# A change to a kernel

A Trainium2 kernel in raw Bass. Each change is traced through the code before it is run; then its result is given, and at the end why.

## The inputs

From the reference program:

~~~python
kernel_name = 'mk_flamingo_gated_d1_seqx_r8_543a25'
~~~

The reference program's inputs, by name, type and shape:

~~~text
x: float32 [128, 64, 128]
ctx_1024: float32 [128, 64, 128]
mask_BxSxS2_bk1: bool [128, 64, 64]
g_xattn: float32 [1]
g_ffn: float32 [1]
L0_xattn_Wq: float32 [128, 128]
L0_xattn_bq: float32 [128]
L0_xattn_Wk: float32 [128, 128]
L0_xattn_bk: float32 [128]
L0_xattn_Wv: float32 [128, 128]
L0_xattn_bv: float32 [128]
L0_ffn_gate_w: float32 [8, 128]
L0_ffn_w1: float32 [8, 128, 128]
L0_ffn_w2: float32 [8, 128, 128]
L0_ffn_w3: float32 [8, 128, 128]
L0_ffn_sw1: float32 [128, 128]
L0_ffn_sw2: float32 [128, 128]
L0_ffn_sw3: float32 [128, 128]
L0_ffn_expert_bias: float32 [8]
~~~

## The kernel

This version passes the check below. Parts that the changes do not touch are left out, as marked.

~~~python
from contextlib import ExitStack
import numpy as np
import concourse.bass as bass
from concourse import mybir
F32 = mybir.dt.float32
F32R = mybir.dt.float32r
U8 = mybir.dt.uint8
U32 = mybir.dt.uint32
I32 = mybir.dt.int32
ALU = mybir.AluOpType
ACT = mybir.ActivationFunctionType
X = mybir.AxisListType.X
P = 128
BATCHES, SEQ, DIM = 128, 64, 128
EXPERTS, TOP_K = 8, 2
TOKENS = BATCHES * SEQ
TILE = P
TILES = 4
GROUP = TILES * TILE
GROUPS = TOKENS // GROUP
ALL_TILES = GROUPS * TILES
PAIR = TILE // SEQ
EPS = 1e-5
SCALE = float(np.float32(1.0) / np.sqrt(np.float32(DIM)))
MASKED = -1e9
FAR = -3e38
PAIRS = EXPERTS * (EXPERTS - 1) // 2
REGION = TOKENS
RECORD = 264
X_AT, S_AT, Q_AT, ID_AT = DIM, 2 * DIM, 2 * DIM + 2, 2 * DIM + 4
# ... lines 31 to 37 stand in the diff
NOWHERE = TOKENS
ROUND = float(3 * 2 ** 22 * TILE)
WCOLS = 3 * DIM
# ... lines 41 to 62 stand in the diff
def slot_count(q):
    return sum(in_quad(k) for k in range(q % SLOTS, q + 1, SLOTS))
def build(nc, x, ctx_t, mask, w_qk, w_v, b_qk, bv_row, bias_row, gates, w_exp, w_sh, out):
    stack = ExitStack()
    with stack:
        def sb(name, shape, dt=F32):
            return stack.enter_context(nc.sbuf_tensor(name, shape, dt))
        def sem(name):
            return stack.enter_context(nc.semaphore(name))
        def ring(name, n, shape, dt=F32):
            whole = sb(name, [P, n] + shape, dt)
            return [whole[:, i] for i in range(n)]
        scratch = nc.dram_tensor("scratch", (PAIRS * REGION + TILE, RECORD), F32, kind="Internal").ap()
        heads = scratch[:PAIRS * REGION].rearrange("(c r) k -> r c k", c=PAIRS)
        rec = sb("rec", [P, ALL_TILES, RECORD])
        nT2 = ring("nT2", 2, [GROUP])
        w = sb("w", [P, EXPERTS, WCOLS])
# ... lines 80 to 84 left out
        bqk, bv, bv_hi, bv_parts = sb("bqk", [P, 2]), sb("bv", [2, DIM]), sb("bv_hi", [2, DIM], F32R), sb("bv_parts", [2, DIM], F32R)
        bias_all = sb("bias_all", [P, EXPERTS])
        gate_in, gate_t = sb("gate_in", [P, 2]), sb("gate_t", [P, 2])
# ... lines 88 to 96 stand in the diff
        first_of = sb("first_of", [P, 6])
        nowhere = sb("nowhere", [P, 4], U32)
        blank = sb("blank", [P, RECORD])
        masked = sb("masked", [P, TILES, SEQ])
        mask_sb = sb("mask_sb", [P, ALL_TILES, SEQ], U8)
        ctx_in = ring("ctx_in", 4, [GROUP])
        stats1, stats2, moments1, moments2 = (sb(n, [P, ALL_TILES, k]) for n, k in (("stats1", 6), ("stats2", 6), ("moments1", 2), ("moments2", 2)))
        var1, var2, rstd1, rstd2, nbias1, nbias2 = (sb(n, [P, ALL_TILES]) for n in ("var1", "var2", "rstd1", "rstd2", "nbias1", "nbias2"))
        nT = ring("nT", 2, [GROUP])
        kT, vals = ring("kT", 2, [GROUP]), ring("vals", 3, [TILES, DIM])
# ... lines 107 to 121 stand in the diff
        whole, tiles_of, ends, early_tiles = (sb(n, [P, PAIRS]) for n in ("whole", "tiles_of", "ends", "early_tiles"))
        le, own_cat, own_facts = sb("le", [P, PAIRS + 1]), sb("own_cat", [P, PAIRS]), sb("own_facts", [P, 5, PAIRS])
# ... lines 124 to 126 left out
        sh_th, sh_act, sh_T = sb("sh_th", [P, GROUP]), sb("sh_act", [P, GROUP]), ring("sh_T", 2, [GROUP])
        got = ring("got", SLOTS, [4, RECORD])
        gT = ring("gT", 3, [TILE])
        act, hid, hT = ring("act", 3, [2, DIM]), ring("hid", 3, [2, DIM]), ring("hT", 3, [2, TILE])
        y_sb = ring("y_sb", SLOTS, [4, DIM])
        banks = [stack.enter_context(nc.psum_tensor(f"bank{i}", [P, GROUP], F32)) for i in range(8)]
        nT_bank, k_bank, v_bank, s_bank, dT_bank, at_bank, n2_bank, side_bank = banks
        gate_ps, back_ps = n2_bank[:, :TILE], n2_bank[:, TILE:2 * TILE]
# ... lines 135 to 141 left out
        mask_in = [sem(f"mask_in{k}") for k in range(2)]
        ident_made, half_made, own_made, fill_made, ones_made, tri_made, iota_made, ids_made, nowhere_made, blank_made, heads_blank, restart_made = (
            sem(n) for n in ("ident_made", "half_made", "own_made", "fill_made", "ones_made", "tri_made", "iota_made",
                             "ids_made", "nowhere_made", "blank_made", "heads_blank", "restart_made"))
        tanh_g, gate_own_made, wsh2_made, wq_made, fold_done, fold_made, cast_made, count_made = (
            sem(n) for n in ("tanh_g", "gate_own_made", "wsh2_made", "wq_made", "fold_done", "fold_made", "cast_made",
                             "count_made"))
        stats1_made, moments1_made, var1_made, neg1_made, rstd1_made, nbias1_made, first_made, ahead_made = (
            sem(n) for n in ("stats1_made", "moments1_made", "var1_made", "neg1_made", "rstd1_made", "nbias1_made", "first_made", "ahead_made"))
        stats2_made, moments2_made, var2_made, neg2_made, rstd2_made, nbias2_made, rec_made = (
            sem(n) for n in ("stats2_made", "moments2_made", "var2_made", "neg2_made", "rstd2_made", "nbias2_made", "rec_made"))
        nT_done, nT_made, k_done, v_done, k_made, v_made = (
            sem(n) for n in ("nT_done", "nT_made", "k_done", "v_done", "k_made", "v_made"))
        scores_done, scores_made, max_made, exp_made, inv_made, scale_made, diag_made = (
# ... lines 156 to 163 stand in the diff
        sh_up_done, sh_gate_done, sh_th_made, sh_act_made, sh_T_made, sh_down_done, sh_out_made = (
            sem(n) for n in ("sh_up_done", "sh_gate_done", "sh_th_made", "sh_act_made", "sh_T_made", "sh_down_done", "sh_out_made"))
        got_in = [sem(f"got_in{i}") for i in range(SLOTS)]
        sent = [sem(f"sent{i}") for i in range(SLOTS)]
        ids_fixed, gT_done, gT_made, up_done, gate_done, act_made, hid_made, hT_done, hT_made, y_done, y_made = (
            sem(n) for n in ("ids_fixed", "gT_done", "gT_made", "up_done", "gate_done", "act_made", "hid_made", "hT_done", "hT_made",
                             "y_done", "y_made"))
        row_of = lambda g: rec[:, TILES * g:TILES * (g + 1), X_AT:X_AT + DIM]
        x_tiles = x.rearrange("(t p) d -> p t d", p=P)
        by_tile = lambda ap: ap[:, :].rearrange("p (t d) -> p t d", t=TILES)
        tile_at = lambda t: slice(t * TILE, (t + 1) * TILE)
        def sync(sp):
            def load_x(g):
                sp.dma_start(row_of(g), x_tiles[:, TILES * g:TILES * (g + 1), :]).then_inc(x_in[g], 16)
            def load_ctx(g):
                if g >= 4:
                    sp.wait_ge(k_done, g - 3)
                    sp.wait_ge(v_done, g - 3)
                sp.dma_start(ctx_in[g % 4], ctx_t[:, g * GROUP:(g + 1) * GROUP]).then_inc(ctx_come[g % 4], 16)
            regs = [sp.alloc_register(f"row{j}") for j in range(4)]
            def gather(q):
# ... lines 185 to 187 left out
                at = [sp.snap(r, min_val=0, max_val=PAIRS * REGION) for r in regs]
                for j in range(in_quad(q)):
                    sp.dma_start(got[q % SLOTS][:, j, :], scratch[bass.ds(at[j], TILE), :]).then_inc(got_in[q % SLOTS], 16)
            def load_mask(k, lo, hi):
                sp.dma_start(mask_sb[:, lo:hi, :], mask[:, lo:hi, :]).then_inc(mask_in[k], 16)
            load_x(0)
            sp.dma_start(wqk[:, :], w_qk).then_inc(qk_in, 16)
            load_ctx(0)
            sp.dma_start(wv[:, :], w_v).then_inc(v_in, 16)
            load_x(1)
            load_ctx(1)
            load_mask(0, 0, 2 * TILES)
            load_x(2)
            load_ctx(2)
            load_x(3)
            load_ctx(3)
            load_mask(1, 2 * TILES, ALL_TILES)
# ... lines 205 to 212 stand in the diff
            for g in range(9, GROUPS):
                load_ctx(g)
                if g == 10:
                    sp.dma_start(w[:, :, :], w_exp).then_inc(w_in, 16)
            for k, (lo, hi) in enumerate(PARTS):
                sp.wait_ge(table_made, TABLE_OPS[k + 1])
                sp.wait_ge(recs_stored[k], 16 * TILES * (EARLY_GROUPS, GROUPS - EARLY_GROUPS)[k])
                for q in range(lo // 4, hi // 4):
# ... lines 221 to 223 left out
        def tensor(pe):
            def attend(g):
# ... lines 226 to 230 left out
                    pe.wait_ge(sh_out_made, g - 2)
                for t in range(TILES):
# ... lines 233 to 239 stand in the diff
                    done = pe.transpose(nT_bank[:, tile_at(t)], rec[:, TILES * g + t, :DIM], ident[:, :])
                done.then_inc(nT_done, 1)
            def make_scores(g):
# ... lines 243 to 246 left out
                for t in range(TILES):
                    for b in range(PAIR):
                        at = slice(t * TILE + b * SEQ, t * TILE + (b + 1) * SEQ)
                        done = pe.matmul(s_bank[b * SEQ:(b + 1) * SEQ, t * SEQ:(t + 1) * SEQ], nT[g % 2][:, at], kT[g % 2][:, at],
                                         start=True, stop=True)
                done.then_inc(scores_done, 1)
# ... lines 253 to 261 left out
            def project_v(g):
# ... lines 263 to 269 left out
                pe.matmul(v_bank[:, :], ones_r[0:2, :], bv_parts[:, :].unsqueeze(1).to_broadcast([2, TILES, DIM]), start=True, stop=False)
                for t in range(TILES):
                    done = pe.matmul(v_bank[:, tile_at(t)], ctx_in[g % 4][:, tile_at(t)], wv[:, :], start=False, stop=(t == TILES - 1))
                done.then_inc(v_done, 1)
            def turn_probs(g):
# ... lines 275 to 277 left out
                for t in range(TILES):
                    done = pe.transpose(dT_bank[:, tile_at(t)], diag[g % 2][:, t, :], ident[:, :])
                done.then_inc(diagT_done, 1)
# ... lines 281 to 287 stand in the diff
            def make_gates(g):
                pe.wait_ge(nT2_made, g + 1)
                if g == 0:
                    pe.wait_ge(wsh_in, 16)
                for t in range(TILES):
                    done = pe.matmul(gate_ps[t * GATE_ROWS:(t + 1) * GATE_ROWS, :], wsh[:, 3 * DIM:], nT2[g % 2][:, tile_at(t)],
                                     start=True, stop=True)
                done.then_inc(gates_done, 1)
            def turn_gates(g):
# ... lines 297 to 303 stand in the diff
                    pe.wait_ge(cast_made, 2)
# ... lines 305 to 311 stand in the diff
                if k == 0:
                    pe.wait_ge(nT_made, GROUPS)
                pe.matmul(count_banks[k][:, 0:PAIRS], ones[:, :], running[:, :].bitcast(F32), start=True, stop=True).then_inc(counts_done, 1)
            def lay_table(k):
                n = PARTS[k][1] - PARTS[k][0]
                pe.wait_ge(table_made, TABLE_OPS[k] + 12)
                for j, column in enumerate((t_row[:, :], mine[:, 2:3], mine[:, 3:4])):
                    done = pe.matmul(count_banks[k][0:1, 64 + j * n:64 + (j + 1) * n], column, ident[:, :n], start=True, stop=True)
                if k:
                    pe.wait_ge(table_made, TABLE_OPS[k] + 14)
                    done = pe.matmul(count_banks[k][:, 64 + 3 * n:64 + 4 * n], low_bc[:, :], ident[:, :n], start=True, stop=True)
                done.then_inc(tabs_done, 1)
            def shared_up(g):
                pe.wait_ge(nT2_made, g + 1)
# ... lines 326 to 334 left out
            def shared_down(g):
# ... lines 336 to 341 left out
                for t in range(TILES):
                    done = pe.matmul(at_bank[:, tile_at(t)], sh_T[g % 2][:, tile_at(t)], wsh2[:, :], start=True, stop=True)
                done.then_inc(sh_down_done, 1)
            regs = [[pe.alloc_register(f"expert{k}_{j}") for j in range(4)] for k in range(2)]
            experts = {}
            def load_experts(i):
                pair = regs[i // 2 % 2]
                pe.load(pair, w_tab[0:1, i:i + 2, :].rearrange("o t e -> o (t e)"))
                for j in range(4):
                    experts[i + j // 2, j % 2] = pe.snap(pair[j], min_val=0, max_val=EXPERTS - 1)
            def turn_sorted(i):
# ... lines 353 to 359 stand in the diff
                pe.wait_ge(*(act_made, 2 * (i - 1)) if i >= 2 else ((sh_act_made, GROUPS), (exp_made, TILES * GROUPS))[i])
                for e in range(2):
# ... lines 362 to 367 left out
            def turn_hidden(i):
# ... lines 369 to 371 left out
                for e in range(2):
                    done = pe.transpose(hT_bank[:, tile_at(e)], hid[i % 3][:, e, :], ident[:, :])
                done.then_inc(hT_done, 1)
            def layer2(i):
                pe.wait_ge(hT_made, i + 1)
                pe.wait_ge(*(y_made, i) if i else (sh_out_made, GROUPS))
                for e in range(2):
                    done = pe.matmul(y_bank[:, :DIM], hT[i % 3][:, e, :], w[:, bass.ds(experts[i, e], 1), 2 * DIM:],
                                     start=(e == 0), stop=(e == 1))
                done.then_inc(y_done, 1)
# ... lines 382 to 386 left out
            for s in range(STEPS):
# ... lines 388 to 392 left out
                    turn_probs(s - 3)
                if 6 <= s:
# ... lines 395 to 404 stand in the diff
                    turn_again(s - 5)
                if 1 <= s <= GROUPS:
# ... lines 407 to 409 left out
                if 5 <= s < GROUPS + 5:
                    shared_up(s - 5)
                    make_gates(s - 5)
# ... lines 413 to 418 stand in the diff
            turn_sorted(1)
            for i in range(SORTED + 2):
# ... lines 421 to 427 left out
                    turn_sorted(i + 2)
                if 1 <= i <= SORTED:
# ... lines 430 to 440 stand in the diff
                ac.wait_ge(nbias1_made, g + 1)
                for t in range(TILES * g, TILES * (g + 1)):
                    ac.activation(rec[:, t, :DIM], rec[:, t, X_AT:X_AT + DIM], ACT.Identity, bias=nbias1[:, t:t + 1],
                                  scale=rstd1[:, t:t + 1]).then_inc(first_made, 1)
            def norm_again(g):
                ac.wait_ge(nbias2_made, g + 1)
                ac.wait_ge(nT_done, g + 1)
                for t in range(TILES * g, TILES * (g + 1)):
                    ac.activation(rec[:, t, :DIM], rec[:, t, X_AT:X_AT + DIM], ACT.Identity, bias=nbias2[:, t:t + 1],
                                  scale=rstd2[:, t:t + 1]).then_inc(rec_made, 1)
# ... lines 451 to 458 left out
            ac.dma_start(bias_all[:, :], bias_row.to_broadcast([P, EXPERTS])).then_inc(bias_in, 16)
            ac.wait_ge(gates_in, 16)
            ac.activation(gate_t[:, :], gate_in[:, :], ACT.Tanh).then_inc(tanh_g, 1)
            norm_first(0)
            ac.wait_ge(fold_done, 1)
            ac.activation(mT[:, :], at_bank[:, 0:DIM], ACT.Copy, scale=SCALE).then_inc(fold_made, 1)
            ac.activation(u_col[:, :], at_bank[:, DIM:DIM + 1], ACT.Copy, scale=SCALE).then_inc(fold_made, 1)
            ac.wait_ge(fold_made, 2)
            ac.wait_ge(ones_made, 1)
            norm_first(1)
            for s in range(1, STEPS):
                if 5 <= s < GROUPS + 5:
                    norm_again(s - 5)
# ... lines 472 to 479 stand in the diff
                    if g >= 2:
                        ac.wait_ge(scores_done, g - 1)
                    ac.activation(nT[g % 2], nT_bank[:, :], ACT.Identity, bias=ones[:, 0:1]).then_inc(nT_made, 1)
                if 2 <= s < GROUPS + 2:
# ... lines 484 to 488 left out
                    for t in range(TILES):
                        ac.activation(probs[g % 2][:, t, :], s_bank[:, t * SEQ:(t + 1) * SEQ], ACT.Exp, bias=neg_max[g % 2][:, t:t + 1],
# ... lines 491 to 501 left out
                if 1 <= s <= GROUPS:
# ... lines 503 to 506 left out
                    ac.activation(vals[g % 3], by_tile(v_bank), ACT.Copy).then_inc(v_made, 1)
                if 3 <= s < GROUPS + 3:
# ... lines 509 to 512 left out
                    ac.activation(diagT[g % 2], by_tile(dT_bank), ACT.Copy).then_inc(diagT_made, 1)
                if 5 <= s < GROUPS + 5:
                    g = s - 5
                    ac.wait_ge(sh_up_done, g + 1)
                    ac.activation(sh_th[:, :], up_banks[0][:, :], ACT.Tanh, scale=0.5).then_inc(sh_th_made, 1)
                    ac.wait_ge(gates_done, g + 1)
# ... lines 519 to 524 stand in the diff
                if i < SORTED:
                    for e in range(2):
# ... lines 527 to 529 left out
                        ac.activation(act[i % 3][:, e, :], up_banks[i % 2][:, tile_at(e)], ACT.Silu,
                                      scale=got[i // 4 % SLOTS][:, i % 4, S_AT + e:S_AT + e + 1]).then_inc(act_made, 1)
# ... lines 532 to 539 left out
        def vector(dve):
# ... lines 541 to 556 left out
            def row_scales(g):
                full = [P, TILES, PAIR]
# ... lines 559 to 563 left out
                dve.tensor_tensor(row_scale[g % 2], row_inv[g % 2].unsqueeze(2).to_broadcast(full),
                                  gate_own[:, :].unsqueeze(1).to_broadcast(full), ALU.mult).then_inc(scale_made, 1)
            def mask_scores(g):
                at = s_bank[:, :TILES * SEQ].rearrange("p (t k) -> p t k", t=TILES)
# ... lines 568 to 570 left out
                dve.copy_predicated(at, mask_sb[:, TILES * g:TILES * (g + 1), :], masked[:, :, :]).then_inc(scores_made, 1)
                dve.wait_ge(scores_made, g + 1)
                if g >= 2:
# ... lines 574 to 664 stand in the diff
                dve.wait_ge(counts_done, k + 1)
                dve.tensor_scalar(whole[:, :], count, up, ROUND, ALU.add, ALU.add).then_inc(table_made, 1)
                dve.tensor_scalar(facts[:, 0, :], count, float(-TILE), 0.0, ALU.add, ALU.max).then_inc(table_made, 1)
                dve.wait_ge(table_made, past + 1)
                dve.tensor_scalar(whole[:, :], whole[:, :], -ROUND, 1.0 / TILE, ALU.add, ALU.mult).then_inc(table_made, 1)
                dve.wait_ge(table_made, past + 3)
                if k:
                    dve.wait_ge(early_made, 3)
                    dve.tensor_tensor(tiles_of[:, :], whole[:, :], early_tiles[:, :], ALU.subtract).then_inc(table_made, 1)
                else:
                    dve.tensor_copy(tiles_of[:, :], whole[:, :]).then_inc(table_made, 1)
                dve.wait_ge(table_made, past + 4)
                dve.tensor_tensor_scan(ends[:, :], ones[:, :PAIRS], tiles_of[:, :], 0.0, ALU.mult, ALU.add).then_inc(table_made, 1)
# ... lines 678 to 680 left out
            def describe_tiles(k):
                past, full = TABLE_OPS[k], [P, 5, PAIRS]
# ... lines 683 to 699 left out
            def write_table(k):
                (lo, hi), n = PARTS[k], PARTS[k][1] - PARTS[k][0]
                at = lambda j, m: count_banks[k][0:1, 64 + j * n:64 + (j + m) * n]
                dve.wait_ge(tabs_done, k + 1)
                dve.tensor_scalar(row_tab[:, lo:hi], at(0, 1), float(PAIRS * REGION), None, ALU.add).then_inc(table_made, 1)
                dve.tensor_copy(w_tab[:, lo:hi, :], at(1, 2).rearrange("o (e t) -> o t e", e=2)).then_inc(table_made, 1)
                if k:
                    at = count_banks[k][:, 64 + 3 * n:64 + 4 * n]
                    dve.tensor_scalar(pad[:, lo:hi], at, rank_of, None, ALU.is_gt).then_inc(table_made, 1)
# ... lines 709 to 715 left out
            def note_categories():
                full = [P, PAIRS, 6]
                first, second = facts[:, 2, :], facts[:, 3, :]
# ... lines 719 to 779 left out
            dve.tensor_scalar(gate_own[:, :], own_half[:, :], gate_t[:, 0:1], None, ALU.mult).then_inc(gate_own_made, 1)
            dve.wait_ge(gate_own_made, 1)
            stats_first((1,))
            for s in range(1, STEPS):
                if 6 <= s:
                    shared_hidden(s - 6)
                if 4 <= s < GROUPS + 4:
                    g = s - 4
                    dve.wait_ge(attn_done, g + 1)
                    dve.tensor_tensor(row_of(g), row_of(g), by_tile(at_bank), ALU.add).then_inc(rows_made, 1)
                if 2 <= s < GROUPS + 2:
# ... lines 791 to 813 stand in the diff
                    note_early()
                if s < len(AHEAD):
                    stats_first(AHEAD[s])
                if s == 5:
                    dve.tensor_scalar(first_of[:, :], steps_of, -0.5, 7.5, ALU.mult, ALU.add).then_inc(count_made, 1)
# ... lines 819 to 827 stand in the diff
                        if i == EARLY:
                            dve.wait_ge(nowhere_made, 1)
                            dve.wait_ge(table_made, TABLE_OPS[2])
                        fix_ids(i // 4)
                    for e in range(2):
# ... lines 833 to 836 left out
                        dve.scalar_tensor_tensor(hid[i % 3][:, e, :], gate_banks[i % 2][:, tile_at(e)],
                                                 got[i // 4 % SLOTS][:, i % 4, Q_AT + e:Q_AT + e + 1], act[i % 3][:, e, :],
# ... lines 839 to 851 stand in the diff
                lo, hi = groups[0], groups[-1] + 1
                at = slice(TILES * lo, TILES * hi)
                pool.wait_ge(moments1_made, TILES * hi)
                pool.tensor_scalar(var1[:, at], moments1[:, at, 1], EPS, None, ALU.add).then_inc(var1_made, hi - lo)
                pool.tensor_scalar(nbias1[:, at], moments1[:, at, 0], -1.0, None, ALU.mult).then_inc(neg1_made, hi - lo)
                pool.wait_ge(var1_made, hi)
                pool.tensor_tensor(rstd1[:, at], var1[:, at], neg_half[:, :TILES * (hi - lo)], ALU.pow).then_inc(rstd1_made, hi - lo)
                pool.wait_ge(rstd1_made, hi)
                pool.wait_ge(neg1_made, hi)
                pool.tensor_tensor(nbias1[:, at], nbias1[:, at], rstd1[:, at], ALU.mult).then_inc(nbias1_made, hi - lo)
            def apply_first(g):
                pool.wait_ge(nbias1_made, g + 1)
                for t in range(TILES * g, TILES * (g + 1)):
                    pool.tensor_scalar(rec[:, t, :DIM], rec[:, t, X_AT:X_AT + DIM], rstd1[:, t:t + 1], nbias1[:, t:t + 1],
                                       ALU.mult, ALU.add).then_inc(ahead_made, 1)
            def invert_again(g):
                at = slice(TILES * g, TILES * (g + 1))
# ... lines 869 to 876 left out
            def spread_probs(g):
                full = [P, TILES, PAIR, SEQ]
# ... lines 879 to 907 left out
            pool.iota(counts_i[:, 0:8], [[-1, EXPERTS]], base=EXPERTS, channel_multiplier=0).then_inc(iota_made, 1)
            pool.iota(counts_i[:, 8:36], [[1, PAIRS]], base=0, channel_multiplier=0).then_inc(iota_made, 1)
            pool.iota(counts_i[:, 36:64], [[1, PAIRS]], base=1 - PAIRS, channel_multiplier=0).then_inc(iota_made, 1)
            pool.iota(counts_i[:, 64:65], [[1, 1]], base=0, channel_multiplier=1).then_inc(iota_made, 1)
            pool.iota(counts_i[:, 65:71], [[1, 6]], base=1, channel_multiplier=0).then_inc(iota_made, 1)
            pool.iota(counts_i[:, 71:72], [[1, 1]], base=0, channel_multiplier=-1).then_inc(iota_made, 1)
# ... lines 914 to 922 stand in the diff
            pool.iota(blank[:, ID_AT:ID_AT + 1].bitcast(U32), [[0, 1]], base=NOWHERE, channel_multiplier=0).then_inc(blank_made, 1)
            pool.iota(nowhere[:, :], [[0, 4]], base=NOWHERE, channel_multiplier=0).then_inc(nowhere_made, 1)
            pool.wait_ge(ids_made, 1)
            pool.iota(rec[:, :, ID_AT].bitcast(U32), [[TILE, ALL_TILES]], base=0, channel_multiplier=1).then_inc(ids_made, 1)
            pool.wait_ge(ids_made, 2)
            pool.wait_ge(blank_made, 2)
            for s in range(1, STEPS):
# ... lines 930 to 932 left out
                    spread_probs(s - 2)
                if 4 <= s < GROUPS + 4:
# ... lines 935 to 942 stand in the diff
                    pool.tensor_scalar(wsh2[:, :], wsh[:, 2 * DIM:3 * DIM], gate_t[:, 1:2], 0.5, ALU.mult, ALU.mult).then_inc(wsh2_made, 1)
                for b, t in SCATTERS[s][1]:
# ... lines 945 to 961 left out
def kernel(**inputs):
# ... lines 963 to 965 left out
    down = lambda w: w.transpose(2, 0, 1)
# ... lines 967 to 987 left out
~~~

## The check

Each version is built for the chip and then run in the instruction-level simulator with its race detector on. The run must end, and the outputs must be finite and agree with the reference within bounds. A version can fail by a data race, a semaphore race, a deadlock, NaN or inf, wrong values, a read of memory that it has not written, or a refusal by the build. The simulator fills memory that was never written with NaN and refuses most reads of bytes that still belong to an earlier tile.

## Change 1, to the kernel above

~~~diff
--- before.py
+++ after.py
@@ -31,7 +31,7 @@
 SLOTS = 6
 SORTED = TOKENS // TILE + PAIRS - 1
 QUADS = -(-SORTED // 4)
-EARLY_GROUPS = 12
+EARLY_GROUPS = 11
 EARLY = (EARLY_GROUPS * GROUP - PAIRS * (TILE - 1)) // TILE // 4 * 4
 PARTS = ((0, EARLY), (EARLY, 4 * QUADS))
 TABLE_OPS = (0, 14, 14 + 17)
@@ -41,22 +41,32 @@
 GATE_ROWS = 32
 SHARED_COLS = 3 * DIM + GATE_ROWS
 STEPS = GROUPS + 6
-AHEAD = [()] + [(2,), (3, 4), (5, 6), (7, 8), (9, 10), (11, 12), (13, 14), (15,)]
-BATCH = 2
-N = TILES * BATCH
-ROUTES = [2 * b + 7 for b in range(GROUPS // BATCH)]
-EARLY_ROUTES = EARLY_GROUPS // BATCH
-COUNT_STEP = ROUTES[EARLY_ROUTES - 1] + 2
-ROUTE_OPS, COUNTED, ROUTED = 28, 23, 28
+AHEAD = [(), (2, 3), (4, 5), (6, 7), (8, 9, 10), (11, 12, 13), (14, 15)]
+ON_POOL = 9
+ACT_NORMS = {1: (2,), 2: (3,), 3: (4,), 4: (5, 6), 5: (7, 8)}
+POOL_NORMS = {4: (9,), 5: (10, 11), 6: (12, 13), 7: (14, 15)}
+ROUTES = [(0, 1)] + [(g, g + 2) for g in range(1, GROUPS - 1, 2)] + [(GROUPS - 1, GROUPS)]
+LAST = len(ROUTES) - 1
+RANKED = {hi + 5: b for b, (lo, hi) in enumerate(ROUTES) if b < LAST}
+SECOND, WEIGHED, PLACED = ({s + k: b for s, b in RANKED.items()} for k in (1, 1, 2))
+SIZES = (TILES, 2 * TILES)
+MOST = 2 * TILES
+EARLY_ROUTES = [hi for lo, hi in ROUTES].index(EARLY_GROUPS) + 1
+COUNT_STEP = EARLY_GROUPS + 7
+ROUTE_OPS, COUNTED, ROUTED = 27, 22, 27
+def tiles_of_batch(b):
+    lo, hi = ROUTES[b]
+    return range(TILES * lo, TILES * hi)
 def scatter_plan():
     plan, ready = {}, []
     for s in range(STEPS):
         n = 4 if s < GROUPS + 4 else len(ready)
         a, ready = ready[:n], ready[n:]
-        ready += [(b, t) for b, ranked in enumerate(ROUTES) if ranked + 2 == s for t in range(N * b, N * (b + 1))]
+        if s in PLACED:
+            ready += [(PLACED[s], t) for t in tiles_of_batch(PLACED[s])]
         m = 0 if s < GROUPS + 2 else len(ready)
         plan[s], ready = (a, ready[:m]), ready[m:]
-    return plan, ready + [(b, t) for b, ranked in enumerate(ROUTES) if ranked + 2 >= STEPS for t in range(N * b, N * (b + 1))]
+    return plan, ready + [(b, t) for b, (lo, hi) in enumerate(ROUTES) if hi + 7 >= STEPS for t in tiles_of_batch(b)]
 SCATTERS, LAST_SCATTERS = scatter_plan()
 def in_quad(q):
     return min(4, SORTED - 4 * q)
@@ -88,9 +98,9 @@
         ident, ones = sb("ident", [P, P]), sb("ones", [P, P])
         minus = sb("minus", [P, P])
         ones_r, minus_r = sb("ones_r", [P, P], F32R), sb("minus_r", [P, P], F32R)
-        restart = sb("restart", [P, PAIRS * N])
+        restart = {n: sb(f"restart{n}", [P, PAIRS * n]) for n in SIZES}
         own_half, gate_own = sb("own_half", [P, PAIR]), sb("gate_own", [P, PAIR])
-        neg_half = sb("neg_half", [P, 2 * TILES])
+        neg_half = sb("neg_half", [P, 3 * TILES])
         counts_i, counts_f = sb("counts_i", [P, 80], I32), sb("counts_f", [P, 80])
         desc, cat_id, cat_low, rank_of, steps_of = (counts_f[:, 0:8], counts_f[:, 8:36], counts_f[:, 36:64],
                                                     counts_f[:, 64:65], counts_f[:, 65:71])
@@ -107,15 +117,15 @@
         probs, diag, diagT = ring("probs", 2, [TILES, SEQ]), ring("diag", 2, [TILES, TILE]), ring("diagT", 2, [TILES, TILE])
         neg_max, row_sum, row_inv = ring("neg_max", 2, [TILES]), ring("row_sum", 2, [TILES]), ring("row_inv", 2, [TILES])
         row_scale = ring("row_scale", 2, [TILES, PAIR])
-        th = sb("th", [P, ALL_TILES, EXPERTS])
+        sig = sb("sig", [P, ALL_TILES, EXPERTS])
         gates_T = sb("gates_T", [P, TILE])
-        sig, ranked, hot = sb("sig", [P, N, EXPERTS]), sb("ranked", [P, N, EXPERTS]), sb("hot", [P, N, EXPERTS])
-        top, w1st, w2nd = sb("top", [P, N]), sb("w1st", [P, N]), sb("w2nd", [P, N])
-        w_pair, hots = sb("w_pair", [P, N, 2]), sb("hots", [P, N, 2, EXPERTS])
-        cat = sb("cat", [P, N])
-        cat_hot, so_far = ring("cat_hot", 2, [PAIRS * N], F32R), ring("so_far", 2, [PAIRS * N], F32R)
-        taken = sb("taken", [P, PAIRS * N])
-        place = sb("place", [P, N])
+        ranked, hot = sb("ranked", [P, MOST, EXPERTS]), sb("hot", [P, MOST, EXPERTS])
+        top, w1st, w2nd = sb("top", [P, MOST]), sb("w1st", [P, MOST]), sb("w2nd", [P, MOST])
+        w_pair, hots = sb("w_pair", [P, MOST, 2]), sb("hots", [P, MOST, 2, EXPERTS])
+        cat = sb("cat", [P, MOST])
+        cat_hot, so_far = ring("cat_hot", 2, [PAIRS * MOST], F32R), ring("so_far", 2, [PAIRS * MOST], F32R)
+        taken = sb("taken", [P, PAIRS * MOST])
+        place = sb("place", [P, MOST])
         running = sb("running", [P, PAIRS], F32R)
         spot = sb("spot", [P, ALL_TILES], U32)
         first_le, facts = sb("first_le", [P, PAIRS, 6]), sb("facts", [P, 5, PAIRS])
@@ -156,8 +166,8 @@
             sem(n) for n in ("scores_done", "scores_made", "max_made", "exp_made", "inv_made", "scale_made", "diag_made"))
         diagT_done, diagT_made, attn_done, rows_made = (
             sem(n) for n in ("diagT_done", "diagT_made", "attn_done", "rows_made"))
-        nT2_done, nT2_made, gates_done, gates_made, back_done, th_made, route_made, pos_done = (
-            sem(n) for n in ("nT2_done", "nT2_made", "gates_done", "gates_made", "back_done", "th_made", "route_made", "pos_done"))
+        nT2_done, nT2_made, gates_done, gates_made, back_done, sig_made, route_made, pos_done = (
+            sem(n) for n in ("nT2_done", "nT2_made", "gates_done", "gates_made", "back_done", "sig_made", "route_made", "pos_done"))
         recs_stored = [sem(f"recs_stored{k}") for k in range(2)]
         counts_done, facts_made, early_made, tabs_done, table_made = (
             sem(n) for n in ("counts_done", "facts_made", "early_made", "tabs_done", "table_made"))
@@ -205,8 +215,10 @@
             sp.dma_start(wsh[:, :], w_sh).then_inc(wsh_in, 16)
             for g in range(4, GROUPS):
                 load_x(g)
-                if g >= 7 and g % 2:
-                    load_ctx((g + 1) // 2)
+                if g == 9:
+                    load_ctx(4)
+            for g in range(5, 9):
+                load_ctx(g)
             sp.wait_ge(blank_made, 2)
             sp.dma_start(heads[:TILE], blank[:, :].unsqueeze(1).to_broadcast([P, PAIRS, RECORD])).then_inc(heads_blank, 16)
             sp.dma_start(scratch[PAIRS * REGION:], blank[:, :]).then_inc(heads_blank, 16)
@@ -233,7 +245,7 @@
                     done = pe.matmul(at_bank[:, tile_at(t)], diagT[g % 2][:, t, :], vals[g % 3][:, t, :], start=True, stop=True)
                 done.then_inc(attn_done, 1)
             def turn_normed(g):
-                pe.wait_ge(*((first_made, TILES * (g + 1)) if g < 2 else (ahead_made, TILES * (g - 1))))
+                pe.wait_ge(*((first_made, TILES * (g + 1)) if g < ON_POOL else (ahead_made, TILES * (g + 1 - ON_POOL))))
                 if g:
                     pe.wait_ge(nT_made, g)
                 for t in range(TILES):
@@ -281,7 +293,7 @@
             def turn_again(g):
                 pe.wait_ge(rec_made, TILES * (g + 1))
                 if g:
-                    pe.wait_ge(th_made, g)
+                    pe.wait_ge(sig_made, g)
                 for t in range(TILES):
                     done = pe.transpose(n2_bank[:, tile_at(t)], rec[:, TILES * g + t, :DIM], ident[:, :])
                 done.then_inc(nT2_done, 1)
@@ -297,7 +309,8 @@
                 pe.wait_ge(gates_made, g + 1)
                 pe.transpose(back_ps, gates_T[:, :], ident[:, :]).then_inc(back_done, 1)
             def find_places(b):
-                by_cat = lambda ap: ap[:, :N * PAIRS].rearrange("p (c t) -> p c t", t=N)
+                n = len(tiles_of_batch(b))
+                by_cat = lambda ap: ap[:, :n * PAIRS].rearrange("p (c t) -> p c t", t=n)
                 at = by_cat(side_bank)
                 pe.wait_ge(route_made, ROUTE_OPS * b + COUNTED)
                 if b == 0:
@@ -305,7 +318,7 @@
                 done = pe.matmul(at, minus_r[:, :], by_cat(cat_hot[b % 2]), start=True, stop=False)
                 done = pe.matmul(at, ones_r[:, :], by_cat(so_far[b % 2]), start=False, stop=(b == 0))
                 if b:
-                    done = pe.matmul(at, ones_r[:, :], running[:, :].unsqueeze(2).to_broadcast([P, PAIRS, N]), start=False, stop=True)
+                    done = pe.matmul(at, ones_r[:, :], running[:, :].unsqueeze(2).to_broadcast([P, PAIRS, n]), start=False, stop=True)
                 done.then_inc(pos_done, 1)
             def count_records(k):
                 pe.wait_ge(route_made, ROUTE_OPS * (EARLY_ROUTES, len(ROUTES))[k])
@@ -353,7 +366,7 @@
                 q = i // 4
                 if i % 4 == 0:
                     pe.wait_ge(got_in[q % SLOTS], 16 * slot_count(q))
-                pe.wait_ge(*(gT_made, i) if i else (th_made, GROUPS))
+                pe.wait_ge(*(gT_made, i) if i else (sig_made, GROUPS))
                 pe.transpose(gT_bank[:, :TILE], got[q % SLOTS][:, i % 4, :DIM], ident[:, :]).then_inc(gT_done, 1)
             def layer1(i):
                 pe.wait_ge(gT_made, i + 1)
@@ -395,10 +408,8 @@
                     turn_gates(s - 6)
                 if 1 <= s <= GROUPS:
                     turn_normed(s - 1)
-                if s - 2 in ROUTES:
-                    find_places(ROUTES.index(s - 2))
-                if s == COUNT_STEP + 1:
-                    lay_table(0)
+                if s in PLACED:
+                    find_places(PLACED[s])
                 if 1 <= s <= GROUPS:
                     project_k(s - 1)
                 if 5 <= s < GROUPS + 5:
@@ -413,6 +424,8 @@
                     shared_gate(s - 5)
                 if s == COUNT_STEP:
                     count_records(0)
+                if s == COUNT_STEP + 1:
+                    lay_table(0)
             pe.wait_ge(table_made, TABLE_OPS[1])
             pe.wait_ge(w_in, 16)
             turn_sorted(0)
@@ -430,11 +443,13 @@
                     turn_hidden(i - 1)
                 if i >= 2:
                     layer2(i - 2)
-                if i == 2:
-                    find_places(len(ROUTES) - 1)
-                if i == 4:
+                if i == 0:
+                    find_places(LAST - 1)
+                if i == 5:
+                    find_places(LAST)
+                if i == 7:
                     count_records(1)
-                if i == 7:
+                if i == 10:
                     lay_table(1)
         def scalar(ac):
             def norm_first(g):
@@ -472,8 +487,8 @@
                 if 6 <= s:
                     g = s - 6
                     ac.wait_ge(back_done, g + 1)
-                    ac.activation(th[:, TILES * g:TILES * (g + 1), :],
-                                  back_ps.rearrange("p (t r) -> p t r", t=TILES)[:, :, :EXPERTS], ACT.Copy).then_inc(th_made, 1)
+                    ac.activation(sig[:, TILES * g:TILES * (g + 1), :],
+                                  back_ps.rearrange("p (t r) -> p t r", t=TILES)[:, :, :EXPERTS], ACT.Copy, bias=0.5, scale=0.5).then_inc(sig_made, 1)
                 if 1 <= s <= GROUPS:
                     g = s - 1
                     ac.wait_ge(nT_done, g + 1)
@@ -519,6 +534,8 @@
                     if g:
                         ac.wait_ge(back_done, g)
                     ac.activation(gates_T[:, :], gate_ps, ACT.Tanh, scale=0.5).then_inc(gates_made, 1)
+                for g in ACT_NORMS.get(s, ()):
+                    norm_first(g)
             copy_sorted(0)
             copy_sorted(1)
             for i in range(SORTED + 1):
@@ -574,91 +591,92 @@
                     dve.wait_ge(exp_made, TILES * (g - 1))
                 dve.tensor_reduce(neg_max[g % 2], at, X, ALU.max, negate=True).then_inc(max_made, 1)
             def rank_first(b):
-                past = ROUTE_OPS * b
-                full = [P, N, EXPERTS]
-                s_, r_, h_, top_ = sig[:, :, :], ranked[:, :, :], hot[:, :, :], top[:, :]
+                tiles, past = tiles_of_batch(b), ROUTE_OPS * b
+                n = len(tiles)
+                full = [P, n, EXPERTS]
+                r_, h_, top_ = ranked[:, :n, :], hot[:, :n, :], top[:, :n]
                 down = desc.unsqueeze(1).to_broadcast(full)
-                dve.wait_ge(th_made, BATCH * (b + 1))
+                dve.wait_ge(sig_made, ROUTES[b][1])
                 dve.wait_ge(bias_in, 16)
                 dve.wait_ge(count_made, 1)
-                dve.tensor_scalar(s_, th[:, N * b:N * (b + 1), :], 0.5, 0.5, ALU.mult, ALU.add).then_inc(route_made, 1)
+                dve.tensor_tensor(r_, sig[:, tiles[0]:tiles[0] + n, :], bias_all[:, :].unsqueeze(1).to_broadcast(full), ALU.add).then_inc(route_made, 1)
                 dve.wait_ge(route_made, past + 1)
-                dve.tensor_tensor(r_, s_, bias_all[:, :].unsqueeze(1).to_broadcast(full), ALU.add).then_inc(route_made, 1)
+                dve.reduce_max(top_, r_, X).then_inc(route_made, 1)
                 dve.wait_ge(route_made, past + 2)
+                dve.tensor_tensor(h_, r_, top_.unsqueeze(2).to_broadcast(full), ALU.is_equal).then_inc(route_made, 1)
+                dve.wait_ge(route_made, past + 3)
+                dve.tensor_tensor(h_, h_, down, ALU.mult).then_inc(route_made, 1)
+                dve.wait_ge(route_made, past + 4)
+                dve.reduce_max(w1st[:, :n], h_, X).then_inc(route_made, 1)
+                dve.wait_ge(route_made, past + 5)
+                dve.tensor_tensor(h_, down, w1st[:, :n].unsqueeze(2).to_broadcast(full), ALU.is_equal).then_inc(route_made, 1)
+            def rank_second(b):
+                n, past = len(tiles_of_batch(b)), ROUTE_OPS * b
+                full = [P, n, EXPERTS]
+                r_, h_, top_ = ranked[:, :n, :], hot[:, :n, :], top[:, :n]
+                down = desc.unsqueeze(1).to_broadcast(full)
+                dve.wait_ge(route_made, past + 6)
+                dve.scalar_tensor_tensor(r_, h_, FAR, r_, ALU.mult, ALU.add).then_inc(route_made, 1)
+                dve.wait_ge(route_made, past + 7)
                 dve.reduce_max(top_, r_, X).then_inc(route_made, 1)
-                dve.wait_ge(route_made, past + 3)
+                dve.wait_ge(route_made, past + 8)
                 dve.tensor_tensor(h_, r_, top_.unsqueeze(2).to_broadcast(full), ALU.is_equal).then_inc(route_made, 1)
-                dve.wait_ge(route_made, past + 4)
+                dve.wait_ge(route_made, past + 9)
                 dve.tensor_tensor(h_, h_, down, ALU.mult).then_inc(route_made, 1)
-                dve.wait_ge(route_made, past + 5)
-                dve.reduce_max(w1st[:, :], h_, X).then_inc(route_made, 1)
-                dve.wait_ge(route_made, past + 6)
-                dve.tensor_tensor(h_, down, w1st[:, :].unsqueeze(2).to_broadcast(full), ALU.is_equal).then_inc(route_made, 1)
-            def rank_second(b):
-                past = ROUTE_OPS * b
-                full = [P, N, EXPERTS]
-                r_, h_, top_ = ranked[:, :, :], hot[:, :, :], top[:, :]
-                down = desc.unsqueeze(1).to_broadcast(full)
-                dve.wait_ge(route_made, past + 7)
-                dve.scalar_tensor_tensor(r_, h_, FAR, r_, ALU.mult, ALU.add).then_inc(route_made, 1)
-                dve.wait_ge(route_made, past + 8)
-                dve.reduce_max(top_, r_, X).then_inc(route_made, 1)
-                dve.wait_ge(route_made, past + 9)
-                dve.tensor_tensor(h_, r_, top_.unsqueeze(2).to_broadcast(full), ALU.is_equal).then_inc(route_made, 1)
                 dve.wait_ge(route_made, past + 10)
-                dve.tensor_tensor(h_, h_, down, ALU.mult).then_inc(route_made, 1)
+                dve.reduce_max(w2nd[:, :n], h_, X).then_inc(route_made, 1)
+            def weigh_pair(b):
+                n, past = len(tiles_of_batch(b)), ROUTE_OPS * b
+                full = [P, n, 2, EXPERTS]
+                tiles = slice(tiles_of_batch(b)[0], tiles_of_batch(b)[0] + n)
+                pair, h_, cat_ = w_pair[:, :n, :], hots[:, :n], cat[:, :n]
                 dve.wait_ge(route_made, past + 11)
-                dve.reduce_max(w2nd[:, :], h_, X).then_inc(route_made, 1)
-            def weigh_pair(b):
-                past = ROUTE_OPS * b
-                full = [P, N, 2, EXPERTS]
-                tiles = slice(N * b, N * (b + 1))
-                dve.wait_ge(route_made, past + 12)
-                dve.tensor_tensor(w_pair[:, :, 0], w1st[:, :], w2nd[:, :], ALU.max).then_inc(route_made, 1)
-                dve.tensor_tensor(w_pair[:, :, 1], w1st[:, :], w2nd[:, :], ALU.min).then_inc(route_made, 1)
-                dve.wait_ge(route_made, past + 14)
-                dve.tensor_tensor(hots[:, :], desc.unsqueeze(1).unsqueeze(1).to_broadcast(full),
-                                  w_pair[:, :, :].unsqueeze(3).to_broadcast(full), ALU.is_equal).then_inc(route_made, 1)
-                dve.tensor_scalar(cat[:, :], w_pair[:, :, 0], -0.5, 1.5, ALU.mult, ALU.add).then_inc(route_made, 1)
-                dve.wait_ge(route_made, past + 16)
-                dve.tensor_tensor(hots[:, :], hots[:, :], sig[:, :, :].unsqueeze(2).to_broadcast(full), ALU.mult).then_inc(route_made, 1)
-                dve.tensor_tensor(cat[:, :], cat[:, :], w_pair[:, :, 0], ALU.mult).then_inc(route_made, 1)
-                dve.wait_ge(route_made, past + 18)
-                dve.reduce_sum(rec[:, tiles, S_AT:S_AT + 2], hots[:, :], X).then_inc(route_made, 1)
-                dve.tensor_tensor(cat[:, :], cat[:, :], w_pair[:, :, 1], ALU.subtract).then_inc(route_made, 1)
-                dve.wait_ge(route_made, past + 20)
+                dve.tensor_tensor(pair[:, :, 0], w1st[:, :n], w2nd[:, :n], ALU.max).then_inc(route_made, 1)
+                dve.tensor_tensor(pair[:, :, 1], w1st[:, :n], w2nd[:, :n], ALU.min).then_inc(route_made, 1)
+                dve.wait_ge(route_made, past + 13)
+                dve.tensor_tensor(h_, desc.unsqueeze(1).unsqueeze(1).to_broadcast(full),
+                                  pair.unsqueeze(3).to_broadcast(full), ALU.is_equal).then_inc(route_made, 1)
+                dve.tensor_scalar(cat_, pair[:, :, 0], -0.5, 1.5, ALU.mult, ALU.add).then_inc(route_made, 1)
+                dve.wait_ge(route_made, past + 15)
+                dve.tensor_tensor(h_, h_, sig[:, tiles, :].unsqueeze(2).to_broadcast(full), ALU.mult).then_inc(route_made, 1)
+                dve.tensor_tensor(cat_, cat_, pair[:, :, 0], ALU.mult).then_inc(route_made, 1)
+                dve.wait_ge(route_made, past + 17)
+                dve.reduce_sum(rec[:, tiles, S_AT:S_AT + 2], h_, X).then_inc(route_made, 1)
+                dve.tensor_tensor(cat_, cat_, pair[:, :, 1], ALU.subtract).then_inc(route_made, 1)
+                dve.wait_ge(route_made, past + 19)
                 dve.scalar_tensor_tensor(rec[:, tiles, Q_AT:Q_AT + 2], rec[:, tiles, S_AT:S_AT + 2], gate_t[:, 1:2],
                                          rec[:, tiles, S_AT:S_AT + 2], ALU.mult, ALU.mult).then_inc(route_made, 1)
             def count_pairs(b):
-                past = ROUTE_OPS * b
-                full = [P, PAIRS, N]
-                by_cat = lambda ap: ap[:, :].rearrange("p (c t) -> p c t", t=N)
-                dve.wait_ge(route_made, past + 20)
+                n, past = len(tiles_of_batch(b)), ROUTE_OPS * b
+                full = [P, PAIRS, n]
+                by_cat = lambda ap: ap[:, :n * PAIRS].rearrange("p (c t) -> p c t", t=n)
+                dve.wait_ge(route_made, past + 19)
                 if b >= 2:
                     dve.wait_ge(pos_done, b - 1)
                 dve.tensor_tensor(by_cat(cat_hot[b % 2]), cat_low.unsqueeze(2).to_broadcast(full),
-                                  cat[:, :].unsqueeze(1).to_broadcast(full), ALU.is_equal).then_inc(route_made, 1)
-                dve.wait_ge(route_made, past + 22)
+                                  cat[:, :n].unsqueeze(1).to_broadcast(full), ALU.is_equal).then_inc(route_made, 1)
+                dve.wait_ge(route_made, past + 21)
                 if b == 0:
-                    dve.wait_ge(restart_made, 2)
-                dve.tensor_tensor_scan(so_far[b % 2][:, :], restart[:, :], cat_hot[b % 2].bitcast(F32)[:, :], 0.0,
+                    dve.wait_ge(restart_made, 4)
+                dve.tensor_tensor_scan(so_far[b % 2][:, :n * PAIRS], restart[n][:, :], cat_hot[b % 2].bitcast(F32)[:, :n * PAIRS], 0.0,
                                        ALU.mult, ALU.add).then_inc(route_made, 1)
             def place_tokens(b):
-                past = ROUTE_OPS * b
-                last = so_far[b % 2].bitcast(F32)[:, :].rearrange("p (c t) -> p c t", t=N)[:, :, N - 1]
+                n, past = len(tiles_of_batch(b)), ROUTE_OPS * b
+                first, width, place_ = tiles_of_batch(b)[0], n * PAIRS, place[:, :n]
+                last = so_far[b % 2].bitcast(F32)[:, :width].rearrange("p (c t) -> p c t", t=n)[:, :, n - 1]
                 dve.wait_ge(pos_done, b + 1)
-                dve.tensor_tensor(taken[:, :], cat_hot[b % 2].bitcast(F32)[:, :], side_bank[:, :N * PAIRS],
+                dve.tensor_tensor(taken[:, :width], cat_hot[b % 2].bitcast(F32)[:, :width], side_bank[:, :width],
                                   ALU.mult).then_inc(route_made, 1)
                 if b:
                     dve.tensor_tensor(running[:, :], running[:, :].bitcast(F32), last, ALU.add).then_inc(route_made, 1)
                 else:
                     dve.tensor_copy(running[:, :], last).then_inc(route_made, 1)
-                dve.wait_ge(route_made, past + 24)
-                dve.reduce_sum(place[:, :], taken[:, :].rearrange("p (c t) -> p t c", t=N), X).then_inc(route_made, 1)
+                dve.wait_ge(route_made, past + 23)
+                dve.reduce_sum(place_, taken[:, :width].rearrange("p (c t) -> p t c", t=n), X).then_inc(route_made, 1)
+                dve.wait_ge(route_made, past + 25)
+                dve.scalar_tensor_tensor(place_, cat[:, :n], float(REGION), place_, ALU.mult, ALU.add).then_inc(route_made, 1)
                 dve.wait_ge(route_made, past + 26)
-                dve.scalar_tensor_tensor(place[:, :], cat[:, :], float(REGION), place[:, :], ALU.mult, ALU.add).then_inc(route_made, 1)
-                dve.wait_ge(route_made, past + 27)
-                dve.tensor_scalar(spot[:, N * b:N * (b + 1)], place[:, :], float((PAIRS - 1) * REGION), None, ALU.add).then_inc(route_made, 1)
+                dve.tensor_scalar(spot[:, first:first + n], place_, float((PAIRS - 1) * REGION), None, ALU.add).then_inc(route_made, 1)
             def count_tiles(k):
                 count, past = count_banks[k][:, 0:PAIRS], TABLE_OPS[k]
                 up = (TILE - 1) / 2 if k else -(TILE - 1) / 2
@@ -791,23 +809,23 @@
                     mask_scores(s - 2)
                 if GROUPS + 2 <= s < GROUPS + 4:
                     stats_again(s - 4)
-                if s - 2 in ROUTES:
-                    place_tokens(ROUTES.index(s - 2))
-                if s - 1 in ROUTES:
-                    rank_second(ROUTES.index(s - 1))
-                if s == COUNT_STEP + 1:
-                    write_table(0)
+                if s in PLACED:
+                    place_tokens(PLACED[s])
+                if s in SECOND:
+                    rank_second(SECOND[s])
                 if 2 <= s < GROUPS + 2:
                     row_scales(s - 2)
                 if 4 <= s < GROUPS + 2:
                     stats_again(s - 4)
                 if 6 <= s:
                     shared_result(s - 6)
-                if s - 1 in ROUTES:
-                    weigh_pair(ROUTES.index(s - 1))
-                    count_pairs(ROUTES.index(s - 1))
-                if s in ROUTES:
-                    rank_first(ROUTES.index(s))
+                if s == COUNT_STEP + 2:
+                    write_table(0)
+                if s in WEIGHED:
+                    weigh_pair(WEIGHED[s])
+                    count_pairs(WEIGHED[s])
+                if s in RANKED:
+                    rank_first(RANKED[s])
                 if s == COUNT_STEP:
                     count_tiles(0)
                     describe_tiles(0)
@@ -819,9 +837,6 @@
                     dve.wait_ge(count_made, 2)
                     dve.tensor_tensor(first_of[:, :], first_of[:, :], steps_of, ALU.mult).then_inc(count_made, 1)
                     note_categories()
-            rank_second(len(ROUTES) - 1)
-            weigh_pair(len(ROUTES) - 1)
-            count_pairs(len(ROUTES) - 1)
             for i in range(SORTED + 2):
                 if i < SORTED:
                     if i % 4 == 0 and i >= EARLY:
@@ -839,13 +854,23 @@
                                                  ALU.mult, ALU.mult).then_inc(hid_made, 1)
                 if i >= 2:
                     copy_result(i - 2)
+                if i == 0:
+                    place_tokens(LAST - 1)
+                if i == 1:
+                    rank_first(LAST)
                 if i == 2:
-                    place_tokens(len(ROUTES) - 1)
+                    rank_second(LAST)
+                if i == 3:
+                    weigh_pair(LAST)
                 if i == 4:
+                    count_pairs(LAST)
+                if i == 5:
+                    place_tokens(LAST)
+                if i == 7:
                     count_tiles(1)
-                if i == 5:
+                if i == 8:
                     describe_tiles(1)
-                if i == 7:
+                if i == 10:
                     write_table(1)
         def gpsimd(pool):
             def invert_first(groups):
@@ -914,9 +939,11 @@
             pool.wait_ge(half_made, 1)
             invert_first((0,))
             pool.memset(rec[:, :, ID_AT:], 0.0).then_inc(ids_made, 1)
-            pool.memset(restart[:, :], 1.0).then_inc(restart_made, 1)
-            pool.wait_ge(restart_made, 1)
-            pool.memset(restart[:, :].rearrange("p (c t) -> p c t", t=N)[:, :, 0], 0.0).then_inc(restart_made, 1)
+            for n in SIZES:
+                pool.memset(restart[n][:, :], 1.0).then_inc(restart_made, 1)
+            pool.wait_ge(restart_made, len(SIZES))
+            for n in SIZES:
+                pool.memset(restart[n][:, :].rearrange("p (c t) -> p c t", t=n)[:, :, 0], 0.0).then_inc(restart_made, 1)
             invert_first((1,))
             pool.memset(blank[:, :], 0.0).then_inc(blank_made, 1)
             pool.wait_ge(blank_made, 1)
@@ -935,8 +962,8 @@
                     invert_again(s - 4)
                 if s < len(AHEAD):
                     invert_first(AHEAD[s])
-                    for g in AHEAD[s]:
-                        apply_first(g)
+                for g in POOL_NORMS.get(s, ()):
+                    apply_first(g)
                 if s == 2:
                     pool.wait_ge(tanh_g, 1)
                     pool.wait_ge(wsh_in, 16)
~~~

### Trace

**1. Hunks in order.**
- EARLY_GROUPS goes 12→11, which alters EARLY and PARTS.
- AHEAD is regrouped. ON_POOL, ACT_NORMS and POOL_NORMS are added. ROUTES becomes (lo, hi) pairs with RANKED/SECOND/WEIGHED/PLACED. ROUTE_OPS, COUNTED and ROUTED become 27, 22, 27. The scatter plan is rewritten.
- `restart` becomes two tensors (n=4, n=8). `neg_half` is widened to 12.
- `th` gives way to a whole-run `sig`; batch buffers take size MOST=8. `th_made` becomes `sig_made`.
- SP: order of x and ctx loads.
- PE: turn_normed waits, turn_again wait, find_places with n on side_bank, turn_sorted wait, the place of find_places, lay_table and count_records.
- ACT: writes `sig` with bias and scale, and runs norm_first for groups 2..8.
- DVE: routing functions renumbered; write_table(0) at COUNT_STEP+2; tail schedule.
- Pool: restart memsets, apply_first by POOL_NORMS.

**2. Constants.** EARLY = (5632−3556)//128 = 16, rounded to 16; PARTS = (0,16),(16,92). For k=1, n=76, and the last column is 64+4·76 = 368, inside the 512 of a bank. For k=0 full tiles are counted by rounding down: at least 2076/128, so 17 full tiles exist for 16 slots.
ROUTES = (0,1),(1,3),(3,5),(5,7),(7,9),(9,11),(11,13),(13,15),(15,16). LAST=8. RANKED = steps 6,8,…,20 for b=0..7. SECOND and WEIGHED are 7,…,21; PLACED is 8,…,22. STEPS=22, so PLACED[22] (b=7) is never reached in the loop; the tail has `place_tokens(LAST - 1)` and `find_places(LAST - 1)` at i=0, which closes it. EARLY_ROUTES=6, COUNT_STEP=18.

**3. Scatter plan.** Does each tile appear once? Batch 0 becomes ready at s=8, scattered at 9; batch 1 (8 tiles) at 10, sent at 11 and 12. Batch 5 becomes ready at 18, where m takes all; batch 6 at 20. LAST_SCATTERS takes hi+7 ≥ 22: b=7 (22) and b=8 (23). Batch 6 has 20 and is excluded. Total 4+6·8 in the loop and 8+4 last, 64. The SP count 16·4·11 = 704 covers tiles 0..43 = batches 0..5, and 320 covers the remaining 20. The lines that choose `recs_stored[k]` and the head-blank wait are left out.

**4. route_made numbering.** rank_first has 6 ops, rank_second 7..11, weigh_pair 12..20, count_pairs 21 and 22, place_tokens 23..27. Each read is checked:
- op 7 waits 6;
- op 8 waits 7;
- op 9 waits 8;
- op 10 waits 9;
- op 11 waits 10;
- ops 12, 13 wait 11;
- ops 14, 15 wait 13;
- ops 16, 17 wait 15;
- ops 18, 19 wait 17;
- op 20 waits 19.

In count_pairs, op 21 reads `cat` after op 19 and waits 19; op 22 waits 21. PE waits 27b+22, so both cat_hot and so_far are complete. In place_tokens, op 25 waits 23 (taken), op 26 waits 25, op 27 waits 26. These explicit waits matter, because the Trainium skill's VectorE page says program order does not make a same-engine read-after-write safe.

**5. Do batches interleave on the one counter?** Step 18 runs place_tokens(5), then rank_first(6); step 19 the rest of 6; step 20 place_tokens(6), rank_first(7). In the tail i=0 places 7, and i=1 starts 8. No batch starts before the previous one's op 27 is issued. The next batch's `past + 1` wait covers op 27, so reuse of place is ordered. `running` is written after pos_done b+1 and read by PE after 27(b+1)+22.

**6. Restart.** Two memsets to 1.0 reach 2, `pool.wait_ge(restart_made, len(SIZES))`, then two column clears reach 4. DVE waits 4. Layout (c t) with t=n matches by_cat with the same n, and scan widths are 112 or 224 on both inputs and the output. Batches 0 and 8 use n=4, the rest n=8.

**7. sig.** ACT writes Copy(0.5·tanh + 0.5), the previous affine; both forms round once, as 0.5·x is exact. Bias and scale are immediates, which the ScalarE page allows. rank_first(b) waits sig_made ≥ hi; group hi−1 is written at ACT step hi+5, the RANKED step: b=0 step 6, b=7 group 14 step 20. rank_first(8) at i=1 waits 16, reached at ACT step 21. `sig` has all 64 tiles, so no slot is reused. n2_bank is rewritten by turn_again(g) after sig_made g, the read of back_ps.

**8. First norms.** ACT order is groups 0,1 before the loop, then 2; 3; 4; 5,6; 7,8. first_made 4(g+1) holds up to g=8 → 36. Pool order is 9; 10,11; 12,13; 14,15: ahead_made 4(g−8), g=9 → 4, g=15 → 28. Inputs: nbias1_made goes 1,2,4,6,8,11,14,16. ACT step 4 needs 7, available at Pool step 3 (8). ACT step 5 needs 9, available at Pool step 4 (11). Pool step 5 needs 12 after AHEAD[5]. Step 7 is past len(AHEAD)=7, and the POOL_NORMS loop stands outside that `if`, so groups 14, 15 are still applied. neg_half[:, :12] fits three groups; its memset is left out.

**9. SP loads.** load_ctx(4) after x(9) waits k_done 1 and v_done 1, from PE step 1. x(10) is first wanted at DVE step 4. PE step 1 needs nothing of it. ctx 5..8 wait 2..5, then the heads follow; the first scatter is step 9 while k_done 5 is PE step 5. No cycle.

**10. Table banks.** Could find_places(6), PE step 20, overwrite the table laid at step 19, since write_table(0) now comes after place_tokens(6) on DVE? That would be fatal if count_banks[0] were side_bank. Its definition is left out, but `if k == 0: pe.wait_ge(nT_made, GROUPS)` guards count_records(0), which is the release of nT_bank; find_places writes only side_bank. The printed wait points to nT_bank. PE's `pe.wait_ge(table_made, TABLE_OPS[1])` before turn_sorted(0) then protects later reuse until write_table(0) is done. Count_records(0) reads `running` after 162 = place_tokens(5), and DVE's next write of it waits for pos_done 7, issued later by PE, whose matmuls complete in order.

**11. Step 18 to 20 cycles.** PE find_places(5) needs DVE step 17; DVE place_tokens(5) needs that; PE count_records at the end of 18 needs 162; DVE count_tiles needs counts_done 1; PE lay_table at 19 needs table_made 12 from DVE step 18; DVE write_table at 20 needs tabs_done 1. Each edge goes forward.

**12. Tail.** PE i=0 find_places(7) waits 27·7+22, reached at DVE step 21. PE i=5 find_places(8) waits 238, from DVE i=4; DVE i=5 places. PE i=7 waits 243, DVE i=7 counts, i=8 describes, PE i=10 lays, DVE i=10 writes. For k=1, the side-bank reads are over by 243. The first late tile is 16: turn_sorted(16) is at PE i=14, after lay_table(1); DVE fix_ids starts at i=16. Last scatters on Pool need DVE i=5, whose hidden rows need only the four early quads in six slots. No cycle found.

**13. Space.** restart grows 448 bytes, neg_half 16, and the small sig of 256 goes: +208 bytes per partition. Not at issue.

**14. Weighing.** The riskiest new access is the later write_table(0) read across find_places(6). It is closed by the `nT_made, GROUPS` wait, which places that table in another bank. Remaining doubt lies in left-out lines: the banks' definition, the scatter waits and neg_half's fill. Nothing printed leads to a failure, so the forecast is that the version passes.

Verdict before the run: it passes the check (chance of passing: 86 in 100).

### Result

The version passed the check. It also gave the right result on a Trainium2 chip.

## Why change 1 passed

A near version deadlocked:

~~~text
DeadlockException: Deadlock detected!
simulate(): machine quiescent with 11 timeline(s) still parked — deadlock:
  Core 0: DVE waits for an instruction of its own.
  Core 0: DVE is stuck at I-8386 (TensorReduce, kernel.py:604): route_made (Sem188) is 212 and must be >= 217. DVE I-8386 (TensorReduce, kernel.py:604) would add 1, but DVE is stuck at it; 30 more instructions would add to it.
  Core 0: PE is stuck at I-2067 (EventSemaphore, just before kernel.py:386): hid_made (Sem222) is 2 and must be >= 4. DVE I-8397 (TensorScalarPtr, kernel.py:852) would add 1, but comes 6 instructions after I-8386, where DVE is stuck; 179 more instructions would add to it.
[cut]
~~~

From that version to this one:

~~~diff
--- before.py
+++ after.py
@@ -444,5 +444,5 @@
                 if i >= 2:
                     layer2(i - 2)
-                if i == 1:
+                if i == 0:
                     find_places(LAST - 1)
                 if i == 5:
@@ -856,11 +856,12 @@
                     copy_result(i - 2)
                 if i == 0:
+                    place_tokens(LAST - 1)
+                if i == 1:
                     rank_first(LAST)
-                if i == 1:
-                    place_tokens(LAST - 1)
+                if i == 2:
                     rank_second(LAST)
-                if i == 2:
+                if i == 3:
                     weigh_pair(LAST)
-                if i == 3:
+                if i == 4:
                     count_pairs(LAST)
                 if i == 5:
~~~

The easiest place to break is the tail, where batches 7 and 8 share `route_made` and every wait is an absolute count from `past = ROUTE_OPS * b`. For batch 8, `past` is 216, so the first `dve.wait_ge(route_made, past + 1)` asks for 217. That count includes all 27 increments of batch 7, the last five of them from `place_tokens(7)`.

In this version `place_tokens(LAST - 1)` stands at `i == 0` and `rank_first(LAST)` at `i == 1`. The count therefore reaches 216 first, and the first operation of batch 8 makes it 217.

The near version had `rank_first(LAST)` at `i == 0` and `place_tokens(LAST - 1)` at `i == 1`. Seven full batches give 189, batch 7 up to `count_pairs` adds 22, and the first operation of batch 8 adds 1. That is 212, the value in the message, at a TensorReduce that needs 217. The five missing increments come later on the same DVE queue, hence "DVE waits for an instruction of its own". PE then starves for `hid_made`.

The rule comes from the code's counting and from the message: a queue cannot pass a wait whose increments it issues later. The chip run gave the right result too.

The trace in hindsight. The forecast was right. Step 5 decided it: "In the tail i=0 places 7, and i=1 starts 8". With step 4's numbering, this is exactly the order that the near version broke; step 12's 211, 238 and 243 recount correctly.

Step 10 rested on an inference about left-out lines: the definition of `count_banks` is not printed, and the `nT_made` wait only suggests the bank. Steps 3 and 8 left the scatter waits and the fill of `neg_half` open. The pass settles that none of these fails the check. Step 14 ranked the table bank as the riskiest access and passed over the shared counter, whose order the near run shows to be the sharper risk.

To carry over. When batches share one semaphore with absolute counts and their phases are moved in a schedule, check that all increments of batch b are issued on the queue before the first counted wait of batch b+1, in the tail as well as in the main loop.
